# A change to a kernel

A Trainium2 kernel in Tile for eight cores. Each change is traced through the code before it is run; then its result is given, and at the end why.

## The inputs

From the reference program:

~~~python
kernel_name = 'mk_macaron_d1_jaxref_r4_055775'
_drawn_inputs = setup_float32
def setup_float32(seed: int=0):
    np.random.seed(seed)
    _w = jnp.asarray
    def _L0_attn_setup():
        import jax, jax.numpy as jnp
        import numpy as np
        D_MODEL = 256
        D_STATE = 16
        D_CONV = 4
        EXPAND = 2
        D_INNER = D_MODEL * EXPAND
        B_SZ = 2
        SEQ = 1024
        key = jax.random.key(0)
        ks = jax.random.split(key, 11)
        rn = lambda i, shape, scale=1.0: jax.random.normal(ks[i], shape, jnp.float32) * scale
        return {'x': rn(0, (B_SZ, SEQ, D_MODEL)), 'W_in': rn(1, (D_MODEL, D_INNER), D_MODEL ** (-0.5)), 'b_in': rn(2, (D_INNER,), 0.01), 'conv_w': rn(3, (D_INNER, 1, D_CONV), 0.1), 'conv_b': rn(4, (D_INNER,), 0.01), 'A': rn(5, (D_STATE, D_STATE), 0.1), 'Bp': rn(6, (D_STATE,)), 'Cp': rn(7, (D_STATE,)), 'Dp': rn(8, (1,)), 'W_out': rn(9, (D_INNER, D_MODEL), D_INNER ** (-0.5)), 'b_out': rn(10, (D_MODEL,), 0.01)}
    _L0_attn_in = _L0_attn_setup()
    def _L0_ffn_setup():
        import jax, jax.numpy as jnp
        import numpy as np
        B, S, H, F, E = (1, 512, 256, 512, 8)
        def _swiglu(x, wg, wu, wd):
            return jax.nn.silu(x @ wg.T) * (x @ wu.T) @ wd.T
        key = jax.random.key(0)
        ks = jax.random.split(key, 8)
        sc = 1.0 / np.sqrt(H)
        scf = 1.0 / np.sqrt(F)
        return {'hidden_states': jax.random.normal(ks[0], (B, S, H), jnp.float32), 'gate_w': jax.random.normal(ks[1], (E, H), jnp.float32) * sc, 'shared_gate': jax.random.normal(ks[2], (F, H), jnp.float32) * sc, 'shared_up': jax.random.normal(ks[3], (F, H), jnp.float32) * sc, 'shared_down': jax.random.normal(ks[4], (H, F), jnp.float32) * scf, 'r_gate': jax.random.normal(ks[5], (E, F, H), jnp.float32) * sc, 'r_up': jax.random.normal(ks[6], (E, F, H), jnp.float32) * sc, 'r_down': jax.random.normal(ks[7], (E, H, F), jnp.float32) * scf}
    _L0_ffn_in = _L0_ffn_setup()
    _d = {'L0_attn_x': _L0_attn_in['x'], 'L0_attn_W_in': _L0_attn_in['W_in'], 'L0_attn_b_in': _L0_attn_in['b_in'], 'L0_attn_conv_w': _L0_attn_in['conv_w'], 'L0_attn_conv_b': _L0_attn_in['conv_b'], 'L0_attn_A': _L0_attn_in['A'], 'L0_attn_Bp': _L0_attn_in['Bp'], 'L0_attn_Cp': _L0_attn_in['Cp'], 'L0_attn_Dp': _L0_attn_in['Dp'], 'L0_attn_W_out': _L0_attn_in['W_out'], 'L0_attn_b_out': _L0_attn_in['b_out'], 'L0_ffn_gate_w': _L0_ffn_in['gate_w'], 'L0_ffn_shared_gate': _L0_ffn_in['shared_gate'], 'L0_ffn_shared_up': _L0_ffn_in['shared_up'], 'L0_ffn_shared_down': _L0_ffn_in['shared_down'], 'L0_ffn_r_gate': _L0_ffn_in['r_gate'], 'L0_ffn_r_up': _L0_ffn_in['r_up'], 'L0_ffn_r_down': _L0_ffn_in['r_down']}
    _x0 = _d['L0_attn_x']
    _d['L0_attn_x'] = jax.random.normal(jax.random.fold_in(jax.random.key(0), 1), (2, 2048, 256), dtype=_x0.dtype)
    del _x0
    return _d
def setup_float32(seed=0):
    import zlib
    import numpy as np
    out = dict(_drawn_inputs(seed))
    spreads = {}
    factors = {'L0_attn_b_in': 5.005, 'L0_attn_b_out': 4.562}
    for name, (base, spread) in spreads.items():
        noise = np.random.default_rng([zlib.crc32(name.encode()), seed]).standard_normal(out[name].shape)
        drawn = base * np.exp(spread * noise) if base else spread * noise
        out[name] = jnp.asarray(drawn.astype(out[name].dtype))
    for name, factor in factors.items():
        out[name] = (out[name] * factor).astype(out[name].dtype)
    return out
def setup_inputs():
    return {k: jnp.asarray(v).astype(jnp.bfloat16) for k, v in setup_float32(0).items()}
~~~

## The kernel

This version passes the check below. Parts that the changes do not touch are left out, as marked.

~~~python
import numpy as np
from concourse import bass, mybir
from concourse.alu_op_type import AluOpType as ALU
from concourse.libnrt import PhysicalAddress, get_dma_mask_from_physical, logical_to_physical_core_id
F32 = mybir.dt.float32
BF = mybir.dt.bfloat16
F16 = mybir.dt.float16
BF_NP = mybir.dt.np(BF)
ACTF = mybir.ActivationFunctionType
AX = mybir.AxisListType
CAP = 32
def input_shard_spec():
    return {
        "L0_attn_x": ("core_a", ("core_b", "hbm"), None),
    }
def _tables():
    sel = np.zeros((8, 16, 384), BF_NP)
    sel1 = np.zeros((8, 128, 8), np.float32)
    for me in range(8):
        q = me % 4
        for d in (1, 2, 3):
            if q - d >= 0:
# ... lines 23 to 28 left out
    cf = np.zeros((128, 64), np.float32)
# ... lines 30 to 39 left out
    cb[:, 384:416] = np.tile(128.0 * np.arange(8), 4)[None, :]
# ... lines 41 to 48 left out
def kernel(tc, ins, outs):
# ... lines 50 to 59 left out
    scr = nc.dram_tensor("kscr", [128 * 640], BF)
# ... lines 61 to 66 left out
    ):
        def psum(shape, dt=F32):
            return psp.tile(shape, dt, tag="ps", name="ps")
        def psum_t(shape, dt=F32):
            return ptr.tile(shape, dt, tag="ptr", name="ptr")
        def psum_s(shape, dt=F32):
            return pset.tile(shape, dt, tag="pset", name="pset")
        pid = nc.sync.partition_id()
        tab1 = per.tile([128, 256], mybir.dt.uint16, name="tab1")
        nc.scalar.dma_start(tab1[:], t1_d[:, :])
        x0b = per.tile([128, 4, 256], BF, name="x0b")
        nc.sync.dma_start(x0b[:], x[0].rearrange("(i p) d -> p i d", p=128))
        ones1 = per.tile([128, 128], BF, name="ones1")
        nc.gpsimd.memset(ones1[:], 1.0)
        gw = per.tile([8, 256], BF, name="gw")
        nc.scalar.dma_start(gw[:], ins["L0_ffn_gate_w"][:, :])
        nat = {}
        def load_nat(nm, src, p_tiles, free, eng):
            t = per.tile([128, p_tiles, free], BF, name=nm)
            eng.dma_start(t[:], src.rearrange("(t p) f -> p t f", p=128))
            nat[nm] = t
        load_nat("sg", ins["L0_ffn_shared_gate"][:], 4, 256, nc.scalar)
        nc.scalar.preload_act_table_set("silu_and_others")
        load_nat("su", ins["L0_ffn_shared_up"][:], 4, 256, nc.sync)
        tab2 = per.tile([128, 672], mybir.dt.uint16, name="tab2")
        nc.sync.dma_start(tab2[:], t2_d[:, :])
        A0 = per.tile([16, 16], BF, name="A0")
        nc.sync.dma_start(A0[:], ins["L0_attn_A"][:, :])
        bc = per.tile([16, 2], BF, name="bc")
        nc.sync.dma_start(bc[:, 0:1], ins["L0_attn_Bp"][:].unsqueeze(1))
        nc.sync.dma_start(bc[:, 1:2], ins["L0_attn_Cp"][:].unsqueeze(1))
        mine = lambda nm: ins[nm][bass.ds(pid, 1)].rearrange("a f d -> (a f) d")
        load_nat("ng", mine("L0_ffn_r_gate"), 4, 256, nc.sync)
        load_nat("nu", mine("L0_ffn_r_up"), 4, 256, nc.sync)
        load_nat("nd", mine("L0_ffn_r_down"), 2, 512, nc.sync)
        load_nat("sd", ins["L0_ffn_shared_down"][:], 2, 512, nc.sync)
        load_nat("win", ins["L0_attn_W_in"][:], 2, 512, nc.sync)
        load_nat("wout", ins["L0_attn_W_out"][:], 4, 256, nc.sync)
        dp = per.tile([1, 512], BF, name="dp")
        nc.gpsimd.memset(dp[:, 1:512], 0.0)
        nc.sync.dma_start(dp[:, 0:1], ins["L0_attn_Dp"][:].unsqueeze(0))
        selt = per.tile([16, 384], BF, name="selt")
        nc.sync.dma_start(selt[:], sel_d[bass.ds(pid, 1)].rearrange("a i f -> (a i) f"))
        sel1t = per.tile([128, 8], F32, name="sel1t")
        nc.sync.dma_start(sel1t[:], sel1_d[bass.ds(pid, 1)].rearrange("a i f -> (a i) f"))
        idf = per.tile([128, 128], F32, name="idf")
        nc.sync.dma_start(idf[:], idf_d[:, :])
        cw = per.tile([128, 4, 4], BF, name="cw")
        nc.sync.dma_start(cw[:], ins["L0_attn_conv_w"][:].rearrange("(t p) o j -> p t (o j)", p=128))
        rows = per.tile([1, 256], BF, name="rows")
        nc.sync.dma_start(rows[:], ins["L0_attn_b_out"][:].unsqueeze(0))
        bor = rows[:]
        boc = per.tile([128, 2], BF, name="boc")
        cb = per.tile([128, 2, 4], BF, name="cb")
        with nc.allow_non_contiguous_dma(reason="small"):
            nc.sync.dma_start(cb[:, 0, :], ins["L0_attn_conv_b"][:].rearrange("(t p) -> p t", p=128))
            nc.sync.dma_start(cb[:, 1, :], ins["L0_attn_b_in"][:].rearrange("(t p) -> p t", p=128))
            nc.sync.dma_start(boc[:], ins["L0_attn_b_out"][:].rearrange("(t p) -> p t", p=128))
        ident = tab1[:, 0:128].bitcast(BF)
        cf = tab1[:, 128:256].bitcast(F32)
        cbt = tab2[:, 0:288].bitcast(BF)
        ch16 = tab2[:, 288:672].bitcast(F16)
        tri = cbt[:, 0:128]
        ones_b = cbt[:, 128:256]
        e128 = cbt[0:1, 256:288]
        iota = ch16[:, 0:256]
        ident16 = ch16[:, 256:384]
        tg = cf[:, 0:2]
        w8 = cf[:, 8:16]
        id16f = cf[0:16, 32:48]
        def turn(src, src_tiles, free):
            n = free // 128
            ps = psum_t([128, n, src_tiles * 128], BF)
            for t in range(src_tiles):
                for k in range(n):
                    nc.tensor.transpose(ps[:, k, t * 128:(t + 1) * 128], src[:, t, k * 128:(k + 1) * 128], ident)
            return ps
        def transpose_w(dst, src, src_tiles, free, eng):
            ps = turn(src, src_tiles, free)
            (nc.scalar.copy if eng is nc.scalar else eng.tensor_copy)(dst, ps[:])
        WG = per.tile([128, 2, 512], BF, name="WG")
        WU = per.tile([128, 2, 512], BF, name="WU")
        WD = per.tile([128, 4, 256], BF, name="WD")
        SG = per.tile([128, 2, 512], BF, name="SG")
        SU = per.tile([128, 2, 512], BF, name="SU")
        SD = per.tile([128, 4, 256], BF, name="SD")
        def stats(src, tiles, scale=None):
            n = len(tiles)
            st = wk.tile([128, n, 6], F32, name="st%d" % n)
            mv = wk.tile([128, n, 2], F32, name="mv%d" % n)
            for j, i in enumerate(tiles):
                nc.vector.bn_stats(st[:, j, :], src(i))
            for j in range(n):
                nc.vector.bn_aggr(mv[:, j, :], st[:, j, :])
            ve = wk.tile([128, n], F32, name="ve%d" % n)
            if scale is None:
                nc.vector.tensor_scalar(ve[:], mv[:, :, 1], 1e-5, None, ALU.add)
            else:
                nc.vector.tensor_scalar(ve[:], mv[:, :, 1], scale, 1e-5, ALU.mult, ALU.add)
            rstd = wk.tile([128, n], F32, name="rstd%d" % n)
            nc.gpsimd.tensor_tensor(rstd[:], ve[:], cf[:, 16:16 + n], ALU.pow)
            return mv, rstd
        class Ffn:
            pass
        def ffn_state(tag):
            f = Ffn()
            f.tag = tag
            f.xh = wk.tile([128, 4, 256], BF, name="xh")
            f.xT = wk.tile([128, 2, 512], BF, name="xT")
            f.PT = wk.tile([128, 2, 4, 128], BF, name="PT", bufs=1)
            f.xr = []
            f.me = wk.tile([128, 4, 8], BF, name="me")
            f.sc = []
            f.res = None
            f.oh = []
            return f
        def flip(f, h, pool):
            ps = pool([128, 2, 256], BF)
            for j in range(2):
                for k in range(2):
                    nc.tensor.transpose(ps[:, k, j * 128:(j + 1) * 128], f.xh[:, 2 * h + j, k * 128:(k + 1) * 128], ident)
            return ps
        def flipped(f, h, ps):
            nc.scalar.copy(f.xT[:, :, h * 256:(h + 1) * 256], ps[:])
        def choose(f, tiles, lg):
            n = len(tiles)
            T_ = lambda nm, shape, dt=F32: wk.tile([128, *shape], dt, name="%s%d" % (nm, n))
            lgs = T_("lgs", [n, 8])
# ... lines 195 to 206 left out
        def rank_in(n, oh, rk, fresh):
            nc.tensor.matmul(rk, ones_b[0:1, :], e128[:, 0:n * 8], start=fresh, stop=False, skip_group_check=True)
            nc.tensor.matmul(rk, tri, oh[:], start=False, stop=True, skip_group_check=True)
        def place(n, oh, rk):
            t1 = wk.tile([128, n, 8], F32, name="t1%d" % n)
            nc.vector.tensor_mul(t1[:], rk, oh[:])
            pos = wk.tile([128, n], F32, name="pos%d" % n)
            nc.vector.reduce_sum(pos[:], t1[:], AX.X)
            return pos
        def squash(f, mr, n):
            sc = wk.tile([128, n], F32, name="sc%d" % n)
            nc.scalar.activation(sc[:], mr[:], ACTF.Tanh, scale=0.5)
            nc.vector.tensor_scalar(sc[:], sc[:], 0.5, 0.5, ALU.mult, ALU.add)
            f.sc += [sc[:, j:j + 1] for j in range(n)]
            return sc
        def xhat(f, src, i, rstd, nmr, j, act):
            if act:
                nc.scalar.activation(f.xh[:, i, :], src(i), ACTF.Identity, bias=nmr[:, j:j + 1], scale=rstd[:, j:j + 1])
            else:
                nc.vector.tensor_scalar(f.xh[:, i, :], src(i), rstd[:, j:j + 1], nmr[:, j:j + 1], ALU.mult, ALU.add)
        def pick(pos, sc, off):
            P = wk.tile([128, 2, 256], BF, name="P")
            for j in range(2):
                nc.vector.tensor_scalar(P[:, j, :], iota, pos[:, off + j:off + j + 1], sc[:, off + j:off + j + 1], ALU.is_equal, ALU.mult)
            return P
        def gather_rows(f, h, P, pool):
            dps = []
            for k in range(2):
                d = pool([128, 2, 256])
                for j in range(2):
                    nc.tensor.matmul(d[:, j, :], f.xh[:, 2 * h + j, k * 128:(k + 1) * 128], P[:, j, :], start=True, stop=True)
                dps.append(d)
            return dps
        def send_rows(f, h, dps):
            xs = wk.tile([128, 8, 2, 2, 32], BF, name="xs")
            for k in range(2):
                (nc.vector.tensor_copy if k else nc.scalar.copy)(xs[:, :, k], dps[k][:].rearrange("p j (e s) -> p e j s", e=8))
            r = wk.tile([128, 8, 128], BF, name="xr")
            f.xr.append(r)
            with tc.collective(replica_groups=groups, shared_outs=[r[:]], sems=1, stream="x%d" % h) as cc:
                inc = cc.remote_dma_broadcast_einops(r[:], xs[:].rearrange("p e k j s -> p e (k j s)"), remote_sem=cc.sems[0],
                                                     rearrange="R p S f -> S p R f")
                cc.wait_inc(cc.sems[0], inc, acquire=[r[:]])
        def spread(tiles, pos):
            n = len(tiles)
            posb = wk.tile([128, n, 128], F16, name="posb%d" % n)
            nc.scalar.copy(posb[:], pos[:].unsqueeze(2).to_broadcast([128, n, 128]))
            return posb
        def onehots(f, tiles, posb):
            n = len(tiles)
            pb = psum_s([128, n, 128])
            for j in range(n):
                nc.tensor.matmul(pb[:, j, :], posb[:, j, :], ident16, start=True, stop=True)
            for sh in range(2):
                nc.vector.tensor_scalar(f.PT[:, sh, tiles[0]:tiles[-1] + 1, :], pb[:], tg[:, sh:sh + 1], None, ALU.is_equal)
        def past_slots(f, tiles, oh, pos):
            n = len(tiles)
            t2 = wk.tile([128, n, 8], F32, name="t2%d" % n)
            e8 = cbt[:, 256:264].unsqueeze(1).to_broadcast([128, n, 8])
            nc.vector.tensor_tensor(t2[:], pos[:].unsqueeze(2).to_broadcast([128, n, 8]), e8, ALU.subtract)
            nc.vector.scalar_tensor_tensor(f.me[:, tiles[0]:tiles[-1] + 1, :], t2[:], float(CAP), oh[:], ALU.is_ge, ALU.mult)
        def count_past(f):
            cnt = psum_s([1, 32])
            nc.tensor.matmul(cnt[:], ones_b[:, 0:1], f.me[:].rearrange("p i e -> p (i e)"), start=True, stop=True)
            f.flag = per.tile([1, 1], mybir.dt.int32, name="flag" + f.tag)
            with nc.allow_low_precision(reason="a count of at most 512"):
                nc.vector.reduce_sum(f.flag[:], cnt[:], AX.X)
        def overflow(f):
            rv = nc.values_load(f.flag[:], min_val=0, max_val=512, skip_runtime_bounds_check_because="a count of this core's 512 tokens")
            with tc.If(rv > 0):
                xo = per.tile([128, 4, 256], BF, name="xo" + f.tag)
                xoT = per.tile([128, 2, 512], BF, name="xoT" + f.tag)
                ovo = per.tile([128, 4, 256], BF, name="ovo" + f.tag)
# ... lines 280 to 288 left out
                code = per.tile([128, 4], F32, name="code" + f.tag)
                ce = per.tile([128, 4, 8], F32, name="ce" + f.tag)
                e9 = per.tile([128, 8], F32, name="e9" + f.tag)
# ... lines 292 to 295 left out
                with tc.For_i(0, 8, 1) as e:
                    W = {}
                    for nm, src, n, free in (("g", "gate", 4, 256), ("u", "up", 4, 256), ("d", "down", 2, 512)):
                        wn = per.tile([128, n, free], BF, name="on" + nm + f.tag, tag="on" + nm)
                        nc.sync.dma_start(wn[:], ins["L0_ffn_r_" + src][bass.ds(e, 1)].rearrange("a (t p) f -> p (a t) f", p=128))
                        W[nm] = per.tile([128, free // 128, n * 128], BF, name="ot" + nm + f.tag, tag="ot" + nm)
# ... lines 302 to 306 left out
                    ho = per.tile([128, 4, 512], BF, name="ho" + f.tag, tag="ho")
# ... lines 308 to 314 left out
                    for i in range(4):
# ... lines 316 to 318 left out
                        m = per.tile([128, 1], F32, name="om%s%d" % (f.tag, i), tag="om")
# ... lines 320 to 324 left out
        def gated(parts, dst, n, hook=None):
# ... lines 326 to 333 left out
            sg = wk.tile([128, 512], BF, name="sg")
# ... lines 335 to 339 left out
        def w_of(W, fi):
            return lambda k: W[:, k, fi * 128:(fi + 1) * 128]
        def ffn_begin(f):
            f.hs = wk.tile([128, 4, 512], BF, name="hs", bufs=1)
            f.hE = [wk.tile([128, 4, 512], BF, name="hE%d" % h, bufs=1) for h in range(2)]
            f.yr, f.acc, f.sum = {}, {}, {}
        def shared(f, h, pairs=(0, 1), hook=None):
            for pr in pairs:
                parts = [(w_of(SG, fi), w_of(SU, fi), lambda k: f.xT[:, k, h * 256:(h + 1) * 256], slice(a * 256, (a + 1) * 256))
                         for a, fi in enumerate((2 * pr, 2 * pr + 1))]
                gated(parts, f.hs[:, 2 * pr:2 * pr + 2, h * 256:(h + 1) * 256], 2, hook)
        def expert(f, h, fis=range(4), hook=None):
            v = f.xr[h][:].rearrange("p c (k t s) -> p k t c s", k=2, t=4)
            for fi in fis:
                gated([(w_of(WG, fi), w_of(WU, fi), lambda k: v[:, k], slice(0, 512))], f.hE[h][:, fi, :], 1, hook)
        def expert_tile(f, i, pairs=(0, 1)):
            h, j = i // 2, i % 2
            v = f.xr[h][:].rearrange("p c (k t s) -> p k t c s", k=2, t=4)
            for pr in pairs:
                parts = [(w_of(WG, fi), w_of(WU, fi), lambda k: v[:, k, 2 * j:2 * j + 2], slice(a * 256, (a + 1) * 256))
                         for a, fi in enumerate((2 * pr, 2 * pr + 1))]
                gated(parts, f.hE[h][:, 2 * pr:2 * pr + 2, j * 256:(j + 1) * 256], 2)
        def down_tile(f, i):
            h, j = i // 2, i % 2
            ys = wk.tile([128, 2, 256], BF, name="ys%d" % j)
# ... lines 365 to 369 left out
            r = wk.tile([128, 2, 256], BF, name="yr%d" % j)
# ... lines 371 to 374 left out
        def down(f, h, hook=None):
            ys = [wk.tile([128, 2, 256], BF, name="ys%d" % tp) for tp in range(2)]
            for tp in range(2):
                y = psum([128, 2, 256])
                for tt in range(2):
                    t = 2 * tp + tt
                    for fi in range(4):
                        nc.tensor.matmul(y[:, tt, :], f.hE[h][:, fi, t * 128:(t + 1) * 128], WD[:, fi, :], start=fi == 0, stop=fi == 3)
                if hook is not None:
                    hook()
                (nc.vector.tensor_copy if tp else nc.scalar.copy)(ys[tp][:], y[:])
            f.yr[h] = [wk.tile([128, 2, 256], BF, name="yr%d" % tp) for tp in range(2)]
            with tc.collective(replica_groups=groups, shared_outs=[r[:] for r in f.yr[h]], sems=2, stream="y%d" % h) as cc:
                incs = [cc.remote_dma_broadcast_einops(r[:], y[:], remote_sem=sem, rearrange="R (S p) t f -> S (R p) t f")
                        for r, y, sem in zip(f.yr[h], ys, cc.sems)]
                for r, inc, sem in zip(f.yr[h], incs, cc.sems):
                    cc.wait_inc(sem, inc, acquire=[r[:]])
        def shared_down(f, h, apart=False):
            if apart:
                banks = [psum_t([128, 256]), psum_s([128, 256])]
                for j in range(2):
                    f.sum[2 * h + j] = banks[j][:]
            else:
                a = psum_t([128, 2, 256])
                f.acc[h] = a
                for j in range(2):
                    f.sum[2 * h + j] = a[:, j, :]
            for j in range(2):
                i = 2 * h + j
                for fi in range(4):
                    nc.tensor.matmul(f.sum[i], f.hs[:, fi, i * 128:(i + 1) * 128], SD[:, fi, :],
                                     start=fi == 0 and (apart or j == 0), stop=False, skip_group_check=True)
                if f.res is not None:
                    nc.tensor.matmul(f.sum[i], f.res[0], f.res[1][:, i, :], start=False, stop=False, skip_group_check=True)
        def combine(f, i):
            for sh in range(2):
                nc.tensor.matmul(f.sum[i], f.PT[:, sh, i, :], f.yr[i // 2][i % 2][:, sh, :],
                                 start=False, stop=sh == 1, skip_group_check=True)
        f1 = ffn_state("a")
        all4 = [0, 1, 2, 3]
        src0 = lambda i: x0b[:, i, :]
        ET = mybir.EngineType
        order = lambda: tc.manual_schedule(engines={ET.PE, ET.Activation, ET.DVE})
        RL = per.tile([16, 128], F32, name="RL")
        Q = per.tile([16, 128], F32, name="Q")
        RLb = per.tile([16, 516], BF, name="RLb")
        RLl = per.tile([16, 512], BF, name="RLl")
        kb = per.tile([128, 640], BF, name="kb")
        T = per.tile([128, 512], BF, name="T")
        PW = per.tile([128, 4, 48], BF, name="PW")
        Sb = per.tile([128, 515], BF, name="Sb")
        M0 = per.tile([128, 515], BF, name="M0")
        W0 = per.tile([16, 2, 128], BF, name="W0")
        Winc = per.tile([128, 2, 512], BF, name="Winc")
        sel1b = per.tile([128, 4], BF, name="sel1b")
        bo128 = per.tile([128, 256], BF, name="bo128")
        WoG = per.tile([128, 4, 16], BF, name="WoG")
        bog = per.tile([128, 16], BF, name="bog")
        ident2 = per.tile([128, 128], BF, name="ident2")
        cwf = per.tile([128, 4, 6], F32, name="cwf")
        hqb = per.tile([16, 2, 128], BF, name="hqb")
        nc.gpsimd.memset(kb[:, 0:128], 0.0)
        nc.gpsimd.memset(bog[:], 0.0)
        nc.gpsimd.memset(bo128[:], 0.0)
        pw = {}
        def power(a, b):
            np_ = psum_s([16, 32])
            nc.tensor.matmul(np_[:, 0:16], pw[a][:, 16:32], pw[b][:, 0:16], start=True, stop=True)
            nc.tensor.matmul(np_[:, 16:32], pw[b][:, 0:16], pw[a][:, 16:32], start=True, stop=True)
            pw[a + b] = per.tile([16, 32], F32, name="PP%d" % (a + b))
            nc.vector.tensor_copy(pw[a + b][:], np_[:])
        def setup_steps():
            pw[1] = per.tile([16, 32], F32, name="PP1")
            nc.scalar.activation(pw[1][:, 0:16], A0[:], ACTF.Tanh)
            nc.vector.tensor_copy(RL[:, 0:1], bc[:, 1:2])
            nc.vector.tensor_copy(Q[:, 127:128], bc[:, 0:1])
            nc.vector.tensor_copy(cwf[:, :, 0:4], cw[:])
            nc.vector.tensor_copy(cwf[:, :, 4:6], cb[:].rearrange("p two t -> p t two"))
            nc.vector.tensor_copy(sel1b[:, 0:3], sel1t[:, 0:3])
            bpb = per.tile([16, 128], BF, name="bpb")
            nc.vector.tensor_copy(bpb[:], bc[:, 0:1].to_broadcast([16, 128]))
            nc.vector.memset(PW[:], 0.0)
            hm = per.tile([16, 2, 3], F32, name="hm")
            nc.vector.memset(hm[:], 0.0)
            yield
            tps = psum_s([16, 16])
            nc.tensor.matmul(tps[:], pw[1][:, 0:16], id16f, start=True, stop=True)
            nc.vector.tensor_copy(pw[1][:, 16:32], tps[:])
            yield
            for m in (1, 2, 4, 8, 16, 32, 64):
                power(m, m)
                r = psum_s([16, 2, 64])
                nc.tensor.matmul(r[:, 0, 0:m], pw[m][:, 0:16], RL[:, 0:m], start=True, stop=True)
                nc.tensor.matmul(r[:, 1, 0:m], pw[m][:, 16:32], Q[:, 128 - m:128], start=True, stop=True)
                nc.vector.tensor_copy(RL[:, m:2 * m], r[:, 0, 0:m])
                nc.vector.tensor_copy(Q[:, 128 - 2 * m:128 - m], r[:, 1, 0:m])
                yield
            power(128, 128)
            yield
            power(256, 128)
            power(256, 256)
            yield
            rl = psum_s([16, 512])
            nc.tensor.matmul(rl[:, 0:128], id16f, RL[:], start=True, stop=True)
            for m in (128, 256, 384):
                nc.tensor.matmul(rl[:, m:m + 128], pw[m][:, 0:16], RL[:], start=True, stop=True)
            r = psum_s([16, 8])
            nc.tensor.matmul(r[:, 0:1], pw[512][:, 0:16], RL[:, 0:1], start=True, stop=True)
            yield
            nc.scalar.copy(RLb[:, 0:512], rl[:])
            nc.vector.tensor_copy(RLb[:, 512:513], r[:, 0:1])
            nc.vector.tensor_sub(RLl[:], rl[:], RLb[:, 0:512])
            qT = psum_s([128, 4, 16])
            for c in range(4):
                rhs = pw[128 * (3 - c)][:, 16:32] if c < 3 else id16f
                nc.tensor.matmul(qT[:, c, :], Q[:], rhs, start=True, stop=True)
            nc.vector.tensor_copy(PW[:, :, 0:16], qT[:])
            yield
            kps = psum_s([128, 512])
            nc.tensor.matmul(kps[:], bpb[:], RLb[:, 0:512], start=True, stop=False)
            nc.tensor.matmul(kps[:], ones_b[0:1, :], dp[:], start=False, stop=False)
            nc.tensor.matmul(kps[:], bpb[:], RLl[:], start=False, stop=True)
            yield
            nc.scalar.copy(kb[:, 128:640], kps[:])
            nc.sync.dma_start(scr[:].rearrange("(p f) -> p f", p=128), kb[:])
            nc.sync.dma_start(T[:], bass.AP(scr, 128, [[639, 128], [1, 512]]))
            hs3 = per.tile([16, 4], F32, name="hs3")
            r = psum_s([16, 8])
            for c in range(4):
                nc.tensor.matmul(r[:, 0:1], PW[:, c, 0:16], ones_b[:, 0:1], start=c == 0, stop=c == 3)
            nc.vector.tensor_copy(hs3[:, 0:1], r[:, 0:1])
            power(512, 512)
            yield
            pwb = per.tile([16, 3, 16], BF, name="pwb")
            for d in range(3):
                nc.vector.tensor_copy(pwb[:, d, :], (id16f, pw[512][:, 16:32], pw[1024][:, 16:32])[d])
            for d in range(2):
                r = psum_s([16, 8])
                nc.tensor.matmul(r[:, 0:1], pw[512][:, 16:32], hs3[:, d:d + 1], start=True, stop=True)
                nc.vector.tensor_copy(hs3[:, d + 1:d + 2], r[:, 0:1])
                yield
            nc.vector.tensor_mul(hm[:, 0, :], hs3[:, 0:3], sel1t[0:16, 4:7])
            nc.vector.tensor_mul(hm[:, 1, 0:2], hs3[:, 0:2], sel1t[0:16, 5:7])
            hq = per.tile([16, 2], F32, name="hq")
            nc.vector.reduce_sum(hq[:], hm[:], AX.X)
            nc.vector.tensor_copy(hqb[:], hq[:].unsqueeze(2).to_broadcast([16, 2, 128]))
            w0p = psum_s([16, 2, 128])
            for d in range(3):
                nc.tensor.matmul(w0p[:, 0, :], pwb[:, d, :], selt[:, d * 128:(d + 1) * 128], start=d == 0, stop=d == 2)
# ... lines 524 to 535 left out
        step = lambda: next(steps, None)
        def router_out():
# ... lines 538 to 541 left out
            WoT = per.tile([128, 2, 512], BF, name="WoT")
# ... lines 543 to 548 left out
            wgf = per.tile([128, 4, 8], F32, name="wgf")
# ... lines 550 to 555 left out
            bgf = per.tile([1, 8], F32, name="bgf")
# ... lines 557 to 559 left out
        with order():
            gps = psum_s([128, 2, 8], BF)
            for k in range(2):
                nc.tensor.transpose(gps[:, k, :], gw[:, k * 128:(k + 1) * 128], ident[0:8, 0:8])
            raw = []
            for h in range(2):
# ... lines 566 to 570 left out
                if h == 0:
                    gwt = per.tile([128, 2, 8], BF, name="gwt")
                    nc.vector.tensor_copy(gwt[:], gps[:])
                    gms = psum_s([128, 8])
                    for k in range(2):
                        nc.tensor.matmul(gms[:], ones1[:], gwt[:, k, :], start=k == 0, stop=k == 1)
            n4 = range(4)
            st = wk.tile([128, 4, 6], F32, name="st4")
            mv = wk.tile([128, 4, 2], F32, name="mv4")
            gwf = per.tile([128, 2, 8], F32, name="gwf")
            gwh = per.tile([128, 2, 16], BF, name="gwh")
            nc.vector.bn_stats(st[:, 0, :], src0(0))
            nc.vector.bn_stats(st[:, 1, :], src0(1))
            nc.vector.scalar_tensor_tensor(gwf[:], gms[:].unsqueeze(1).to_broadcast([128, 2, 8]), -1.0 / 256, gwt[:], ALU.mult, ALU.add)
            nc.vector.bn_stats(st[:, 2, :], src0(2))
            nc.vector.tensor_copy(gwh[:, :, 0:8], gwf[:])
            nc.vector.bn_stats(st[:, 3, :], src0(3))
            nc.vector.tensor_sub(gwh[:, :, 8:16], gwf[:], gwh[:, :, 0:8])
            for i in n4:
                nc.vector.bn_aggr(mv[:, i, :], st[:, i, :])
            ve = wk.tile([128, 4], F32, name="ve4")
            nc.vector.tensor_scalar(ve[:], mv[:, :, 1], 1e-5, None, ALU.add)
            rstd = wk.tile([128, 4], F32, name="rstd4")
            nc.gpsimd.tensor_tensor(rstd[:], ve[:], cf[:, 16:20], ALU.pow)
            xr0 = per.tile([128, 2, 512], BF, name="xr0")
            for h in range(2):
                nc.scalar.copy(xr0[:, :, h * 256:(h + 1) * 256], raw[h][:])
            lg = psum_s([128, 4, 16])
            for i in range(4):
                for k in range(2):
                    nc.tensor.matmul(lg[:, i, :], xr0[:, k, i * 128:(i + 1) * 128], gwh[:, k, :], start=k == 0, stop=k == 1)
            sgp = turn(nat["sg"], 4, 256)
            rk = psum_s([128, 4, 8])
            nmr = wk.tile([128, 4], F32, name="nmr4")
            mr = wk.tile([128, 4], F32, name="mr4")
            mx, oh = choose(f1, all4, lg[:])
            rank_in(4, oh, rk[:], True)
            nc.vector.tensor_mul(mr[:], mx[:], rstd[:])
            nc.vector.scalar_tensor_tensor(nmr[:], mv[:, :, 0], -1.0, rstd[:], ALU.mult, ALU.mult)
            xhat(f1, src0, 0, rstd, nmr, 0, False)
            pos = place(4, oh, rk[:])
            sup = turn(nat["su"], 4, 256)
            xhat(f1, src0, 1, rstd, nmr, 1, False)
            xhat(f1, src0, 2, rstd, nmr, 2, True)
            sc = squash(f1, mr, 4)
            xhat(f1, src0, 3, rstd, nmr, 3, True)
            P0 = pick(pos, sc, 0)
            P1 = pick(pos, sc, 2)
            nc.scalar.copy(SG[:], sgp[:])
            d0 = gather_rows(f1, 0, P0, psum)
            x0p = flip(f1, 0, psum_t)
# ... lines 622 to 628 left out
            shared(f1, 0, (0,))
            wgp = turn(nat["ng"], 4, 256)
            nc.scalar.copy(WG[:], wgp[:])
            step()
            shared(f1, 0, (1,))
            nc.vector.tensor_scalar(ident2[:], ident, 2.0, None, ALU.mult)
            f1.res = (ident2[:], x0b)
            wup = turn(nat["nu"], 4, 256)
            nc.scalar.copy(WU[:], wup[:])
            past_slots(f1, *f1.oh[0], pos)
            shared(f1, 1, (0, 1), step)
            count_past(f1)
            expert(f1, 0, [0], step)
            wdp = turn(nat["nd"], 2, 512)
            nc.vector.tensor_copy(WD[:], wdp[:])
            step()
            expert(f1, 0, [1, 2, 3], step)
            wcs = psum_t([128, 512])
            for k in range(2):
                nc.tensor.matmul(wcs[:], ones_b, nat["win"][:, k, :], start=k == 0, stop=k == 1)
            sdp = turn(nat["sd"], 2, 512)
            nc.vector.tensor_copy(SD[:], sdp[:])
            step()
            wcm = per.tile([128, 512], F32, name="wcm")
            nc.scalar.activation(wcm[:], wcs[:], ACTF.Copy, scale=-1.0 / 256)
            for k in range(2):
                nc.gpsimd.tensor_add(Winc[:, k, :], nat["win"][:, k, :], wcm[:])
            expert(f1, 1, [0], step)
            posb = spread(all4, pos)
            down(f1, 0, step)
            expert(f1, 1, [1], step)
            onehots(f1, all4, posb)
            expert(f1, 1, [2, 3], step)
            shared_down(f1, 0)
            step()
            down(f1, 1, step)
            shared_down(f1, 1)
            for _ in steps:
                pass
        overflow(f1)
        nc.gpsimd.tensor_copy(bo128[0:1, :], bor)
        dg = per.tile([128, 4, 6, 128], BF, name="dg")
        for t in range(4):
            for j in (5, 0, 1, 2, 3, 4):
                nc.gpsimd.tensor_scalar(dg[:, t, j, :], ident, cwf[:, t, j:j + 1], None, ALU.mult)
        x1b = wk.tile([128, 4, 256], BF, name="xh")
        xl = per.tile([128, 4, 256], BF, name="xl")
        xT = wk.tile([128, 2, 512], BF, name="xT")
        xlT = per.tile([128, 2, 512], BF, name="xlT")
        U = per.tile([128, 4, 512], BF, name="U")
        Vb = per.tile([128, 2, 48], BF, name="Vb")
        pay = per.tile([16, 2, 512], BF, name="pay")
        E = per.tile([128, 2, 512], BF, name="E")
        zsb = per.tile([128, 4, 515], BF, name="zsb")
        yT = per.tile([128, 4, 512], BF, name="yT")
        x2 = per.tile([128, 4, 256], F32, name="x2")
        f2 = ffn_state("b")
        half = lambda h: slice(2 * h, 2 * h + 2)
        rstds = {}
        zp, ops2 = {}, {}
        def residual(h, first):
            a = f1.acc[h]
            if first == bool(h):
                nc.scalar.activation(x1b[:, half(h), :], a[:], ACTF.Copy, scale=0.5)
            else:
                rstds[h] = stats(lambda i: a[:, i % 2, :], [2 * h, 2 * h + 1], 0.25)[1]
        def weigh(h):
            PWr = wk.tile([128, 2, 48], BF, name="PWr")
            nc.vector.tensor_mul(PWr[:], PW[:, half(h), :], rstds[h][:].unsqueeze(2).to_broadcast([128, 2, 48]))
            for j in range(2):
                for k in range(2):
                    nc.tensor.matmul(V[:, k, :], x1b[:, 2 * h + j, k * 128:(k + 1) * 128], PWr[:, j, :],
                                     start=h + j + k == 0, stop=h + j == 2, skip_group_check=True)
        def flip_res(src, h, pool):
            ps = pool([128, 2, 256], BF)
            for j in range(2):
                for k in range(2):
                    nc.tensor.transpose(ps[:, k, j * 128:(j + 1) * 128], src[:, 2 * h + j, k * 128:(k + 1) * 128], ident)
            return ps
        def up_in(i):
            ups = psum([128, 512])
            for k in range(2):
                nc.tensor.matmul(ups[:], xT[:, k, i * 128:(i + 1) * 128], Winc[:, k, :], start=k == 0, stop=k == 1)
            return ups
        def up_out(i, ups):
            r = rstds[i // 2][:, i % 2:i % 2 + 1]
            if i % 2:
                nc.vector.tensor_scalar(U[:, i, :], ups[:], r, None, ALU.mult)
            else:
                nc.scalar.activation(U[:, i, :], ups[:], ACTF.Copy, scale=r)
        def local(hh, tp):
            z = psum([128, 2, 256])
            zp[hh, tp] = z
            for tt in range(2):
                t = 2 * tp + tt
                for c in range(2 * hh + 2):
                    lo = max(0, c * 128 - hh * 256)
                    d0 = hh * 256 + lo - c * 128
                    nc.tensor.matmul(z[:, tt, lo:256], U[:, c, t * 128:(t + 1) * 128], T[:, d0:d0 + 256 - lo],
                                     start=c == 0 and tt == 0, stop=False, skip_group_check=True)
                nc.tensor.matmul(z[:, tt, :], dg[:, t, 5, :], Sb[:, 3 + hh * 256:259 + hh * 256],
                                 start=False, stop=False, skip_group_check=True)
        def carried(hh):
            hc = slice(3 + hh * 256, 259 + hh * 256)
            for t in range(4):
                nc.tensor.matmul(zp[hh, t // 2][:, t % 2, :], E[:, 0, t * 128:(t + 1) * 128], M0[:, hc], start=False, stop=True, skip_group_check=True)
            for tp in range(2):
                (nc.scalar.copy if tp else nc.vector.tensor_copy)(zsb[:, 2 * tp:2 * tp + 2, hc], zp[hh, tp][:])
        def logits(hh):
            for j in range(2):
                sl = slice((2 * hh + j) * 128, (2 * hh + j + 1) * 128)
                lg = lgrk[:, hh, j]
                for k in range(2):
                    nc.tensor.matmul(lg[:, 0:16], xT[:, k, sl], gwh[:, k, :], start=hh + j + k == 0, stop=False, skip_group_check=True)
                for k in range(2):
                    nc.tensor.matmul(lg[:, 0:8], xlT[:, k, sl], gwh[:, k, 0:8], start=False, stop=False, skip_group_check=True)
                nc.tensor.matmul(lg[:, 0:16], ones_b, bog[:], start=False, stop=False, skip_group_check=True)
        def conv(hh, tp):
            yp = psum([128, 2, 256])
            for tt in range(2):
                t = 2 * tp + tt
                for j in range(4):
                    nc.tensor.matmul(yp[:, tt, :], dg[:, t, j, :], zsb[:, t, hh * 256 + j:hh * 256 + j + 256], start=j == 0, stop=False)
                nc.tensor.matmul(yp[:, tt, :], dg[:, t, 4, :], Sb[:, 3 + hh * 256:259 + hh * 256], start=False, stop=True)
            return yp
        def conv_out(hh, tp, yp):
            nc.scalar.activation(yT[:, 2 * tp:2 * tp + 2, hh * 256:(hh + 1) * 256], yp[:], ACTF.Silu)
        def carry_residual(hh):
            op = psum([128, 2, 256])
            ops2[hh] = op
            for j in range(2):
                i = 2 * hh + j
                nc.tensor.matmul(op[:, j, :], ident, x1b[:, i, :], start=j == 0, stop=False, skip_group_check=True)
                nc.tensor.matmul(op[:, j, :], ident, xl[:, i, :], start=False, stop=False, skip_group_check=True)
                nc.tensor.matmul(op[:, j, :], ones_b, bo128[:], start=False, stop=False, skip_group_check=True)
        def project(hh):
            for j in range(2):
                i = 2 * hh + j
                for t in range(4):
                    nc.tensor.matmul(lgrk[:, hh, j, 0:16], yT[:, t, i * 128:(i + 1) * 128], WoG[:, t, :], start=False, stop=t == 3, skip_group_check=True)
            for j in range(2):
                i = 2 * hh + j
                for t in range(4):
                    nc.tensor.matmul(ops2[hh][:, j, :], yT[:, t, i * 128:(i + 1) * 128], nat["wout"][:, t, :], start=False, stop=t == 3, skip_group_check=True)
        class Front:
            def __init__(r, hh):
                r.hh, r.tiles = hh, [2 * hh, 2 * hh + 1]
            def choose(r):
                r.mx, r.oh = choose(f2, r.tiles, lgrk[:, r.hh, :, 0:16])
            def measure(r):
                op = ops2[r.hh]
                r.mv, r.rstd = stats(lambda i: op[:, i % 2, :], r.tiles)
                nc.scalar.copy(x2[:, half(r.hh), :], op[:])
            def place(r):
                rank_in(2, r.oh, lgrk[:, r.hh, :, 16:24], False)
                r.pos = place(2, r.oh, lgrk[:, r.hh, :, 16:24])
            def normalise(r):
                mr = wk.tile([128, 2], F32, name="mr2")
                nc.vector.tensor_mul(mr[:], r.mx[:], r.rstd[:])
                nmr = wk.tile([128, 2], F32, name="nmr2")
                nc.vector.scalar_tensor_tensor(nmr[:], r.mv[:, :, 0], -1.0, r.rstd[:], ALU.mult, ALU.mult)
                sc = wk.tile([128, 2], F32, name="sc2")
                nc.scalar.activation(sc[:], mr[:], ACTF.Tanh, scale=0.5)
                src = lambda i: x2[:, i, :]
                xhat(f2, src, r.tiles[1], r.rstd, nmr, 1, False)
                xhat(f2, src, r.tiles[0], r.rstd, nmr, 0, True)
                nc.vector.tensor_scalar(sc[:], sc[:], 0.5, 0.5, ALU.mult, ALU.add)
                f2.sc += [sc[:, 0:1], sc[:, 1:2]]
                r.sc = sc
            def pick(r):
                r.P = pick(r.pos, r.sc, 0)
            def send(r):
                send_rows(f2, r.hh, gather_rows(f2, r.hh, r.P, psum_t))
            def flip(r):
                flipped(f2, r.hh, flip(f2, r.hh, psum))
            def spread(r):
                r.posb = spread(r.tiles, r.pos)
            def onehots(r):
                onehots(f2, r.tiles, r.posb)
        with order():
            V = psum_s([128, 2, 48])
            for i in range(4):
                combine(f1, i)
            residual(1, True)
            residual(0, True)
            residual(0, False)
            residual(1, False)
            fl1 = flip_res(x1b, 1, psum)
            nc.scalar.copy(xT[:, :, 256:512], fl1[:])
            fl0 = flip_res(x1b, 0, psum)
            nc.scalar.copy(xT[:, :, 0:256], fl0[:])
            sps = psum_s([128, 512])
            for c in range(4):
                nc.tensor.matmul(sps[:, c * 128:512], ones_b, T[:, 0:512 - c * 128], start=c == 0, stop=False, skip_group_check=True)
            nc.tensor.matmul(sps[:], hqb[:, 0, :], RLb[:, 1:513], start=False, stop=True, skip_group_check=True)
            weigh(0)
            u0 = up_in(0)
            nc.scalar.copy(Sb[:, 3:515], sps[:])
            weigh(1)
            nc.vector.tensor_copy(Vb[:], V[:])
            u1 = up_in(1)
            pps = [psum_s([48, 256]) for _ in range(2)]
            for g in range(2):
                for k in range(2):
                    nc.tensor.matmul(pps[g][:], Vb[:, k, :], Winc[:, k, g * 256:(g + 1) * 256], start=k == 0, stop=k == 1)
                for a in range(2):
                    (nc.scalar.copy if g else nc.vector.tensor_copy)(pay[:, a, g * 256:(g + 1) * 256], pps[g][32 * a:32 * a + 16, :])
            with tc.collective(replica_groups=groups, shared_outs=[E[:]], sems=1, stream="st") as cc:
                (recv,) = cc.sems
# ... lines 838 to 848 left out
            local(0, 1)
            mps = psum_s([128, 512])
            nc.tensor.matmul(mps[:], W0[:, 0, :], RLb[:, 1:513], start=True, stop=True)
            nc.scalar.copy(M0[:, 3:515], mps[:])
            mp2 = psum_s([128, 4])
            nc.tensor.matmul(mp2[:, 0:3], W0[:, 1, :], RLb[:, 510:513], start=True, stop=True)
# ... lines 855 to 919 left out
        fin = per.tile([128, 4, 256], BF, name="fin")
        def emit2(f, i):
            nc.vector.scalar_tensor_tensor(fin[:, i, :], f.sum[i], 0.5, x2[:, i, :], ALU.mult, ALU.add)
        ov = out[:].rearrange("b s d -> (b s) d").rearrange("(r i p) d -> p i r d", r=8, p=128)
        land = [per.tile([128, 8, 256], BF, name="land%d" % i) for i in range(4)]
        def emit_out(tag, tiles, copies):
            with tc.collective(replica_groups=groups, shared_outs=[land[i][:] for i in tiles], sems=len(tiles), stream="out" + tag) as cc:
                for arm in tc.SwitchCoreId([ET.Pool, ET.SP]):
# ... lines 928 to 943 left out
        with order():
# ... lines 945 to 955 left out
            after = per.tile([1, 16], BF, name="after")
# ... lines 957 to 964 left out
~~~

## The check

Each version is built for the chip and then run in the instruction-level simulator with its race detector on. The run must end, and the outputs must be finite and agree with the reference within bounds. A version can fail by a data race, a semaphore race, a deadlock, NaN or inf, wrong values, a read of memory that it has not written, or a refusal by the build. The simulator fills memory that was never written with NaN and refuses most reads of bytes that still belong to an earlier tile. Tile gives a tile its slot at its first write; tiles of one tag take their slots in the order in which the code first writes them, while other ready work may be reordered; a deadlock over slots is found when the kernel is built.

## Change 1, to the kernel above

~~~diff
--- before.py
+++ after.py
@@ -102,9 +102,6 @@
         load_nat("sd", ins["L0_ffn_shared_down"][:], 2, 512, nc.sync)
         load_nat("win", ins["L0_attn_W_in"][:], 2, 512, nc.sync)
         load_nat("wout", ins["L0_attn_W_out"][:], 4, 256, nc.sync)
-        dp = per.tile([1, 512], BF, name="dp")
-        nc.gpsimd.memset(dp[:, 1:512], 0.0)
-        nc.sync.dma_start(dp[:, 0:1], ins["L0_attn_Dp"][:].unsqueeze(0))
         selt = per.tile([16, 384], BF, name="selt")
         nc.sync.dma_start(selt[:], sel_d[bass.ds(pid, 1)].rearrange("a i f -> (a i) f"))
         sel1t = per.tile([128, 8], F32, name="sel1t")
@@ -150,7 +147,7 @@
         SG = per.tile([128, 2, 512], BF, name="SG")
         SU = per.tile([128, 2, 512], BF, name="SU")
         SD = per.tile([128, 4, 256], BF, name="SD")
-        def stats(src, tiles, scale=None):
+        def stats(src, tiles, eps=1e-5):
             n = len(tiles)
             st = wk.tile([128, n, 6], F32, name="st%d" % n)
             mv = wk.tile([128, n, 2], F32, name="mv%d" % n)
@@ -158,13 +155,8 @@
                 nc.vector.bn_stats(st[:, j, :], src(i))
             for j in range(n):
                 nc.vector.bn_aggr(mv[:, j, :], st[:, j, :])
-            ve = wk.tile([128, n], F32, name="ve%d" % n)
-            if scale is None:
-                nc.vector.tensor_scalar(ve[:], mv[:, :, 1], 1e-5, None, ALU.add)
-            else:
-                nc.vector.tensor_scalar(ve[:], mv[:, :, 1], scale, 1e-5, ALU.mult, ALU.add)
             rstd = wk.tile([128, n], F32, name="rstd%d" % n)
-            nc.gpsimd.tensor_tensor(rstd[:], ve[:], cf[:, 16:16 + n], ALU.pow)
+            nc.gpsimd.tensor_scalar(rstd[:], mv[:, :, 1], eps, -0.5, ALU.add, ALU.pow)
             return mv, rstd
         class Ffn:
             pass
@@ -418,7 +410,10 @@
         RL = per.tile([16, 128], F32, name="RL")
         Q = per.tile([16, 128], F32, name="Q")
         RLb = per.tile([16, 516], BF, name="RLb")
-        RLl = per.tile([16, 512], BF, name="RLl")
+        RLl = per.tile([17, 512], BF, name="RLl")
+        pwx = per.tile([16, 4, 32], F32, name="pwx")
+        nc.gpsimd.memset(RLl[:], 0.0)
+        nc.sync.dma_start(RLl[16:17, 0:1], ins["L0_attn_Dp"][:].unsqueeze(0))
         kb = per.tile([128, 640], BF, name="kb")
         T = per.tile([128, 512], BF, name="T")
         PW = per.tile([128, 4, 48], BF, name="PW")
@@ -441,8 +436,8 @@
             np_ = psum_s([16, 32])
             nc.tensor.matmul(np_[:, 0:16], pw[a][:, 16:32], pw[b][:, 0:16], start=True, stop=True)
             nc.tensor.matmul(np_[:, 16:32], pw[b][:, 0:16], pw[a][:, 16:32], start=True, stop=True)
-            pw[a + b] = per.tile([16, 32], F32, name="PP%d" % (a + b))
-            nc.vector.tensor_copy(pw[a + b][:], np_[:])
+            pw[a + b] = pwx[:, 3 - (a + b) // 128, :] if a + b in (128, 256, 384) else per.tile([16, 32], F32, name="PP%d" % (a + b))
+            nc.vector.tensor_copy(pw[a + b][:, 0:32], np_[:])
         def setup_steps():
             pw[1] = per.tile([16, 32], F32, name="PP1")
             nc.scalar.activation(pw[1][:, 0:16], A0[:], ACTF.Tanh)
@@ -451,8 +446,10 @@
             nc.vector.tensor_copy(cwf[:, :, 0:4], cw[:])
             nc.vector.tensor_copy(cwf[:, :, 4:6], cb[:].rearrange("p two t -> p t two"))
             nc.vector.tensor_copy(sel1b[:, 0:3], sel1t[:, 0:3])
-            bpb = per.tile([16, 128], BF, name="bpb")
-            nc.vector.tensor_copy(bpb[:], bc[:, 0:1].to_broadcast([16, 128]))
+            bpb = per.tile([17, 128], BF, name="bpb")
+            nc.vector.memset(bpb[:], 1.0)
+            nc.vector.tensor_copy(bpb[0:16, :], bc[:, 0:1].to_broadcast([16, 128]))
+            nc.vector.tensor_copy(pwx[:, 3, :].rearrange("p (a j) -> p a j", a=2), id16f.unsqueeze(1).to_broadcast([16, 2, 16]))
             nc.vector.memset(PW[:], 0.0)
             hm = per.tile([16, 2, 3], F32, name="hm")
             nc.vector.memset(hm[:], 0.0)
@@ -474,25 +471,22 @@
             power(256, 128)
             power(256, 256)
             yield
-            rl = psum_s([16, 512])
-            nc.tensor.matmul(rl[:, 0:128], id16f, RL[:], start=True, stop=True)
-            for m in (128, 256, 384):
-                nc.tensor.matmul(rl[:, m:m + 128], pw[m][:, 0:16], RL[:], start=True, stop=True)
+            rl = psum_s([128, 128])
+            nc.tensor.matmul(rl[:], pwx[:].rearrange("p b j -> p (b j)"), RL[:], start=True, stop=True)
             r = psum_s([16, 8])
             nc.tensor.matmul(r[:, 0:1], pw[512][:, 0:16], RL[:, 0:1], start=True, stop=True)
             yield
-            nc.scalar.copy(RLb[:, 0:512], rl[:])
+            for m in range(4):
+                nc.scalar.copy(RLb[:, m * 128:(m + 1) * 128], rl[32 * (3 - m):32 * (3 - m) + 16, :])
             nc.vector.tensor_copy(RLb[:, 512:513], r[:, 0:1])
-            nc.vector.tensor_sub(RLl[:], rl[:], RLb[:, 0:512])
+            for m in range(4):
+                nc.vector.tensor_sub(RLl[0:16, m * 128:(m + 1) * 128], rl[32 * (3 - m):32 * (3 - m) + 16, :], RLb[:, m * 128:(m + 1) * 128])
             qT = psum_s([128, 4, 16])
-            for c in range(4):
-                rhs = pw[128 * (3 - c)][:, 16:32] if c < 3 else id16f
-                nc.tensor.matmul(qT[:, c, :], Q[:], rhs, start=True, stop=True)
+            nc.tensor.matmul(qT[:], Q[:], pwx[:, :, 16:32], start=True, stop=True)
             nc.vector.tensor_copy(PW[:, :, 0:16], qT[:])
             yield
             kps = psum_s([128, 512])
-            nc.tensor.matmul(kps[:], bpb[:], RLb[:, 0:512], start=True, stop=False)
-            nc.tensor.matmul(kps[:], ones_b[0:1, :], dp[:], start=False, stop=False)
+            nc.tensor.matmul(kps[:], bpb[0:16, :], RLb[:, 0:512], start=True, stop=False)
             nc.tensor.matmul(kps[:], bpb[:], RLl[:], start=False, stop=True)
             yield
             nc.scalar.copy(kb[:, 128:640], kps[:])
@@ -588,10 +582,8 @@
             nc.vector.tensor_sub(gwh[:, :, 8:16], gwf[:], gwh[:, :, 0:8])
             for i in n4:
                 nc.vector.bn_aggr(mv[:, i, :], st[:, i, :])
-            ve = wk.tile([128, 4], F32, name="ve4")
-            nc.vector.tensor_scalar(ve[:], mv[:, :, 1], 1e-5, None, ALU.add)
             rstd = wk.tile([128, 4], F32, name="rstd4")
-            nc.gpsimd.tensor_tensor(rstd[:], ve[:], cf[:, 16:20], ALU.pow)
+            nc.gpsimd.tensor_scalar(rstd[:], mv[:, :, 1], 1e-5, -0.5, ALU.add, ALU.pow)
             xr0 = per.tile([128, 2, 512], BF, name="xr0")
             for h in range(2):
                 nc.scalar.copy(xr0[:, :, h * 256:(h + 1) * 256], raw[h][:])
@@ -635,14 +627,16 @@
             f1.res = (ident2[:], x0b)
             wup = turn(nat["nu"], 4, 256)
             nc.scalar.copy(WU[:], wup[:])
+            step()
             past_slots(f1, *f1.oh[0], pos)
             shared(f1, 1, (0, 1), step)
-            count_past(f1)
             expert(f1, 0, [0], step)
+            posb = spread(all4, pos)
             wdp = turn(nat["nd"], 2, 512)
             nc.vector.tensor_copy(WD[:], wdp[:])
             step()
             expert(f1, 0, [1, 2, 3], step)
+            onehots(f1, all4, posb)
             wcs = psum_t([128, 512])
             for k in range(2):
                 nc.tensor.matmul(wcs[:], ones_b, nat["win"][:, k, :], start=k == 0, stop=k == 1)
@@ -650,14 +644,15 @@
             nc.vector.tensor_copy(SD[:], sdp[:])
             step()
             wcm = per.tile([128, 512], F32, name="wcm")
-            nc.scalar.activation(wcm[:], wcs[:], ACTF.Copy, scale=-1.0 / 256)
+            wc2 = per.tile([128, 512], F32, name="wc2")
+            nc.scalar.activation(wcm[:], wcs[:], ACTF.Copy, scale=-2.0 / 256)
             for k in range(2):
-                nc.gpsimd.tensor_add(Winc[:, k, :], nat["win"][:, k, :], wcm[:])
+                nc.gpsimd.tensor_add(wc2[:], nat["win"][:, k, :], wcm[:])
+                nc.gpsimd.tensor_add(Winc[:, k, :], nat["win"][:, k, :], wc2[:])
             expert(f1, 1, [0], step)
-            posb = spread(all4, pos)
             down(f1, 0, step)
             expert(f1, 1, [1], step)
-            onehots(f1, all4, posb)
+            count_past(f1)
             expert(f1, 1, [2, 3], step)
             shared_down(f1, 0)
             step()
@@ -691,7 +686,7 @@
             if first == bool(h):
                 nc.scalar.activation(x1b[:, half(h), :], a[:], ACTF.Copy, scale=0.5)
             else:
-                rstds[h] = stats(lambda i: a[:, i % 2, :], [2 * h, 2 * h + 1], 0.25)[1]
+                rstds[h] = stats(lambda i: a[:, i % 2, :], [2 * h, 2 * h + 1], 4e-5)[1]
         def weigh(h):
             PWr = wk.tile([128, 2, 48], BF, name="PWr")
             nc.vector.tensor_mul(PWr[:], PW[:, half(h), :], rstds[h][:].unsqueeze(2).to_broadcast([128, 2, 48]))
@@ -813,14 +808,14 @@
             residual(0, True)
             residual(0, False)
             residual(1, False)
+            sps = psum_s([128, 512])
+            for c in range(4):
+                nc.tensor.matmul(sps[:, c * 128:512], ones_b, T[:, 0:512 - c * 128], start=c == 0, stop=False, skip_group_check=True)
+            nc.tensor.matmul(sps[:], hqb[:, 0, :], RLb[:, 1:513], start=False, stop=True, skip_group_check=True)
             fl1 = flip_res(x1b, 1, psum)
             nc.scalar.copy(xT[:, :, 256:512], fl1[:])
             fl0 = flip_res(x1b, 0, psum)
             nc.scalar.copy(xT[:, :, 0:256], fl0[:])
-            sps = psum_s([128, 512])
-            for c in range(4):
-                nc.tensor.matmul(sps[:, c * 128:512], ones_b, T[:, 0:512 - c * 128], start=c == 0, stop=False, skip_group_check=True)
-            nc.tensor.matmul(sps[:], hqb[:, 0, :], RLb[:, 1:513], start=False, stop=True, skip_group_check=True)
             weigh(0)
             u0 = up_in(0)
             nc.scalar.copy(Sb[:, 3:515], sps[:])
~~~

### Trace

1. Hunks in order.
   - `dp`, its memset and its DMA are removed.
   - `stats` takes `eps`; the `ve` tile goes, and one Pool `tensor_scalar` (add, pow) replaces the DVE op plus the Pool `tensor_tensor`.
   - `RLl` grows to 17 partitions, with a Pool memset and a 2-byte DMA of Dp. `pwx` [16,4,32] is new.
   - `power` places results 128, 256 and 384 in `pwx`.
   - `bpb` grows to 17 rows. Identity goes into `pwx[:, 3, :]`.
   - `rl` becomes [128,128] from one matmul. There are four copies, four subtractions and one `qT` matmul, and `kps` loses the `dp` matmul.
   - The first statistics lose `ve4`.
   - One `step()` is added. `spread` and `onehots` move earlier, and `count_past` moves later.
   - `wcm` is doubled, and `wc2` and `Winc` are formed by two adds.
   - `residual` passes `4e-5`. The `sps` matmuls move ahead of the flips.

2. Is the removed `dp` still read? Its only printed reader was `nc.tensor.matmul(kps[:], ones_b[0:1, :], dp[:], ...)`, which is removed too. Its replacement is row 16 of `RLl` against row 16 of `bpb`.
   - `nc.gpsimd.memset(RLl[:], 0.0)` writes all 17 rows. Then `nc.sync.dma_start(RLl[16:17, 0:1], ...)` overwrites one element with a [1,1] source. This write-after-write pair crosses engines on a tracked tile, so the DMA carries a wait.
   - `nc.vector.memset(bpb[:], 1.0)` writes 17 rows, and the copy then replaces rows 0 to 15 with Bp.
   - The subtractions write `RLl[0:16, ...]` only, so row 16 survives.
   - Column 0 of `kps` gains 1.0*Dp, and columns 1 to 511 gain 0. The old matmul added the same.
   - The first `kps` matmul uses `bpb[0:16, :]` with the 16-row `RLb` (K=16 on both sides). The last uses 17 and 17. Every operand starts at partition 0.

3. Statistics. Old unscaled form: (v+1e-5) raised to the entries `cf[:, 16:16+n]`. Those entries are set in the partly left out `_tables`; the name `rstd` and the new constant agree on -0.5.
   - `nc.gpsimd.tensor_scalar(rstd[:], mv[:, :, 1], eps, -0.5, ALU.add, ALU.pow)` reads and writes SBUF tiles, so the Pool engine touches no PSUM.
   - The shapes are [128,n] on both sides, and the input steps 8 bytes.
   - `mv` is written by `bn_aggr` on DVE for every j before this read. The cross-engine wait falls on a tracked tile.
   - The Pool engine already ran `pow` with a tensor exponent and `tensor_scalar` with a pointer. The Trainium skill does not list ALU functions per engine, and nothing printed forbids the combination.

4. Does the scaled case change values? The old value is (0.25v+1e-5)^-0.5 = 2(v+4e-5)^-0.5. The new one is (v+4e-5)^-0.5, exactly half. Printed readers of `rstds`:
   - `up_out` multiplies `ups`, which is `xT @ Winc`.
   - `weigh` scales `PW` into `V`, which later meets `Winc` in `pps`.

   So `Winc` must double. With `scale=-2.0 / 256`, `wcm` is -2*mean. `wc2 = W + wcm`, then `Winc = W + wc2 = 2W - 2 mean`, which is twice the old value. Doubling in bf16 adds no rounding. Both printed paths balance. Lines 838 to 848 and 855 to 919 are left out, so a further reader of `rstds` there cannot be checked.

5. `wc2` is one tile used for k=0 and k=1. The sequence is write, read into `Winc[:, 0]`, write, read into `Winc[:, 1]`, all on Pool. The Trainium skill warns that a Pool instruction reading partitions that a different core wrote is unsafe without a wait. Here each core reads its own partitions at the same positions, and the dependencies are tracked as well. Closed.

6. `power` indices: 128 gives 3-1=2, 256 gives 1, 384 gives 0. Results 2 to 64, 512 and 1024 keep their own tiles.
   - The m=64 trip writes `pwx[:, 2, :]`, `power(128,128)` writes slot 1, and `power(256,128)` writes slot 0.
   - Slot 3 gets identity in both 16-column halves, since `id16f.unsqueeze(1)` is broadcast to [16,2,16].
   - All 128 columns are written before the `rl` matmul, so none of it is unwritten memory.
   - An access pattern instead of a tile is sliced by `pw[a][:, 16:32]`, which a [16,32] pattern supports. The changed `[:, 0:32]` works for both kinds.

7. `rl` rows: output row is 32*b+j.
   - Block m needs `pw[128*m][:, 0:16]`, which sits at b=3-m, so rows begin at 32*(3-m): m=0 is 96, m=1 is 64, m=3 is 0. These match the code.
   - The stationary operand is [16,128], the moving one [16,128], and the output takes 512 bytes per partition.
   - Rows 16 to 31 of each block hold the transposed half's product and are not read.

8. Is the subtraction legal with `rl[96:112]` and `RLb` at partition 0? By the Trainium skill's VectorE page, the back end compares the start partitions of SBUF inputs, and the hang condition needs two SBUF tensor inputs in different quadrants. Here one input is PSUM and one is SBUF. The limit of one PSUM tensor input is also kept. A 16-row window at 0, 32, 64 or 96 stays inside its quadrant. Scalar copies and DVE reads share the `rl` bank, and Tile serialises same-bank pairs.

9. `qT`: column block c must use `pw[128*(3-c)][:, 16:32]`. `pwx[:, c, 16:32]` holds that for c=0,1,2, and identity for c=3. The moving shape [16,4,16] gives 64 columns, and the output is [128,4,16]. `start=True` covers the whole group.

10. Slots of `pset` under the fixed order. The tiles held across a yield are `rl` with `r` (yield 12) and `kps` (yield 14).
    - Question: can `onehots` or `count_past` now ask for a bank while both `rl` and `r` are held, with their readers later in the DVE and Activation order? That would deadlock with two banks.
    - If `gated` calls its hook once, and s steps run inside left-out lines 622 to 628, then the calls before `onehots` are s + 1 (WG) + 1 (WU) + 2 + 1 + 1 + 3 = s+9.
    - With s=0, `onehots` comes after yield 9 (the m=64 trip), whose banks are all read already.
    - `count_past` comes after s + 9 + 1 + 1 + 2 + 1 = s+14, where only `kps` is held. `rl` with `r` needs two banks, since DVE copies `r` before it subtracts from `rl`, so the pool has at least two.
    - Only s=3 would put `onehots` on yield 12. `gated` and lines 622 to 628 are left out, so this stays a residual risk and not a finding.

11. The moved pieces' data: `posb` reads `pos`, written by `place` long before. `onehots` writes `f.PT`, which `combine` reads in the later block. `count_past` reads `f.me`, which the unmoved `past_slots` writes. `f.flag` is still written before `overflow(f1)`. The added `step()` only advances the generator, and `for _ in steps` drains the rest.

12. `sps` moved: it reads `T`, `hqb` and `RLb`, all made by the steps drained in the previous block. `sps` is first written before `V` in both versions. `sps` is freed by the `Sb` copy and `V` by the `Vb` copy, both ahead of `pps` in the order. The flips use the `psum` tag, so no new cycle arises.

13. Space: `wc2` adds 2 KiB and `pwx` 512 bytes, while `dp` and three PP tiles leave. The net growth is about 1 KiB, and the total cannot be formed from the printed lines.

14. No fault is established. The riskiest new access is the subtraction from `rl[96:112]`, closed by its mix of one PSUM and one SBUF input and by `pwx` being fully written. What remains is the `pset` position of `onehots` and unseen readers of `rstds`. The forecast is a pass.

Verdict before the run: it passes the check (chance of passing: 82 in 100).

### Result

The version was refused by the build.

~~~text
AssertionError: tensor_scalar on nc.gpsimd: op0=add and op1=pow must each be one of bypass, add, subtract, mult, max, min, is_equal, is_gt, is_ge, is_le, is_lt, the Pool engine's TENSOR_SCALAR op set (neuron-cc: NCC_IXCG966 "Instruction engine check failed (Pool)"; a bit-vector op pair is a Vector-engine-only form there, NCC_IBIR766). not_equal and the bit-vector ops run on nc.vector.tensor_scalar; divide, pow, mod and abs_max on neither engine's tensor_scalar
~~~

## Trying a fix

The message refuses a Pool `tensor_scalar` with op0=add and op1=pow: its op set has add but no pow, and pow is on neither engine's `tensor_scalar`. The change wrote that pair twice, in `stats` with `eps` and in the first statistics with `1e-5`; the message does not say which call raised it. Before the change, pow ran only as a Pool `tensor_tensor` with the exponents `cf[:, 16:16 + n]`, which passed the build. This repair returns pow to that form and puts the sum in a tile of its own, at both places. Moving the op to `nc.vector` would not help: by the message, pow is on neither engine's `tensor_scalar`. The add can stay on Pool, which spares the Vector engine as the change intended, and `eps` keeps the value 4e-5 that the doubled `Winc` balances.

~~~diff
--- before.py
+++ after.py
@@ -157,5 +157,7 @@
                 nc.vector.bn_aggr(mv[:, j, :], st[:, j, :])
             rstd = wk.tile([128, n], F32, name="rstd%d" % n)
-            nc.gpsimd.tensor_scalar(rstd[:], mv[:, :, 1], eps, -0.5, ALU.add, ALU.pow)
+            ve = wk.tile([128, n], F32, name="ve%d" % n)
+            nc.gpsimd.tensor_scalar(ve[:], mv[:, :, 1], eps, None, ALU.add)
+            nc.gpsimd.tensor_tensor(rstd[:], ve[:], cf[:, 16:16 + n], ALU.pow)
             return mv, rstd
         class Ffn:
@@ -584,5 +586,7 @@
                 nc.vector.bn_aggr(mv[:, i, :], st[:, i, :])
             rstd = wk.tile([128, 4], F32, name="rstd4")
-            nc.gpsimd.tensor_scalar(rstd[:], mv[:, :, 1], 1e-5, -0.5, ALU.add, ALU.pow)
+            ve = wk.tile([128, 4], F32, name="ve4")
+            nc.gpsimd.tensor_scalar(ve[:], mv[:, :, 1], 1e-5, None, ALU.add)
+            nc.gpsimd.tensor_tensor(rstd[:], ve[:], cf[:, 16:20], ALU.pow)
             xr0 = per.tile([128, 2, 512], BF, name="xr0")
             for h in range(2):
~~~

Both refused pairs are gone: add is in the listed Pool set, and the `tensor_tensor` pow is the form the passing version used. The `ve` tiles cost the few bytes they cost before, and each Pool core reads back its own partitions. What the refusal may have hidden remains: the `pset` order of `onehots` and `count_past`, the subtraction from `rl[96:112]`, and left-out readers of `rstds`. None shows a fault in printed code, so a pass is likelier. Chance of passing: 84 in 100.

The patched version passed the check.

The run confirms that the build accepts add alone in a Pool `tensor_scalar` and pow in a Pool `tensor_tensor`, and that the check accepts the whole; the patched version was not run on a chip. The patch cures the fault at both places. It gives up the fused single instruction and brings `ve` back, but keeps the add on Pool, `eps` and the doubled `Winc`. No run tested either of the two hunks alone.

## Why change 1 failed

The deciding rule is in the build's message: a Pool `tensor_scalar` accepts an op only from its listed set. The builder asserts when the call is traced, before any scheduling, so shapes, data and slots play no part. Before the change, the separate `ve` tile protected these lines: the first op stood in a Vector `tensor_scalar`, and the power took its exponents from a table.

On a chip. The build refuses this version, so no program exists and nothing reaches a chip.

The trace in hindsight. Step 3 went wrong. It saw both facts, "The Pool engine already ran `pow` with a tensor exponent and `tensor_scalar` with a pointer", and joined them into a legality that no line shows. It then closed with "nothing printed forbids the combination", which is the absence of a rule.

The printed code gave a hint, not proof: the earlier kernel did the add on `nc.vector` and spent table columns `cf[:, 16:20]` on a `tensor_tensor` pow, while its printed Pool `tensor_scalar`, for `dg`, used only `ALU.mult`. Step 14 then ranked the `rl` subtraction as riskiest and left this call out.

Step 4's "which is twice the old value" holds only up to rounding. Doubling alone is exact, but `wc2` is rounded to fp32 before the second add, so `Winc` need not be exactly twice the old value. Its balance does hold within the bounds of the check, since the patched version keeps `4e-5` and the doubled `Winc` and passes. The patched version also keeps the moved `onehots` and `count_past`, so the residual risk of step 10 did not stop it.

To carry over. When a change fuses two operations into one Pool `tensor_scalar`, check each op against the set that this instruction accepts; `pow` being accepted in `tensor_tensor` on the same engine does not make it legal there.
